# A change to a kernel

A Trainium2 kernel in Tile for eight cores. Each change is traced through the code before it is run; then its result is given, and at the end why.

## The inputs

From the reference program:

~~~python
kernel_name = 'mk_metaformer_d1_conv_nhwc128_9d13c5'
~~~

The reference program's inputs, by name, type and shape, before any split over the cores:

~~~text
x: bfloat16 [4, 256, 128, 128]
L0_conv_wq: bfloat16 [256, 256]
L0_conv_wk: bfloat16 [256, 256]
L0_conv_wv: bfloat16 [256, 256]
L0_conv_wo: bfloat16 [256, 256]
L0_conv_rq: bfloat16 [16, 16, 128, 128]
L0_conv_rk: bfloat16 [16, 16, 128, 128]
L0_conv_rv: bfloat16 [16, 16, 128, 128]
L0_conv_Gq: bfloat16 [16, 1, 1, 1]
L0_conv_Gk: bfloat16 [16, 1, 1, 1]
L0_conv_Gv1: bfloat16 [16, 1, 1, 1]
L0_conv_Gv2: bfloat16 [16, 1, 1, 1]
L0_ffn_gate_w: bfloat16 [64, 128]
L0_ffn_gate_b: bfloat16 [64]
L0_ffn_weight1: bfloat16 [64, 129, 512]
L0_ffn_weight2: bfloat16 [64, 513, 128]
~~~

## The kernel

This version passes the check below. Parts that the changes do not touch are left out, as marked.

~~~python
import concourse.bass as bass
from concourse import mybir
from concourse.masks import make_identity
dt = mybir.dt
AF = mybir.ActivationFunctionType
ALU = mybir.AluOpType
AX = mybir.AxisListType
GROUPS = [list(range(8))]
CORES = ("core_a", "core_b", "hbm")
def input_shard_spec():
    return {
        "x": (None, None, CORES, None),
        "L0_conv_rq": (None, CORES, None, None),
        "L0_conv_rk": (None, CORES, None, None),
        "L0_conv_rv": (None, CORES, None, None),
        "L0_conv_Gq": (CORES, None, None, None),
        "L0_conv_Gk": (CORES, None, None, None),
        "L0_ffn_weight1": (CORES, None, None),
        "L0_ffn_weight2": (CORES, None, None),
    }
def kernel(tc, ins, outs):
    nc = tc.nc
# ... lines 23 to 25 left out
    ACT, DVE, POOL, PE, SP = nc.scalar, nc.vector, nc.gpsimd, nc.tensor, nc.sync
    QK = 2 * 32 * 1024
    VV = 128 * 384
    SLOT = QK + VV
    snd = [nc.dram_tensor(f"snd{n}", [8, SLOT], bf16) for n in range(8)]
    rcv = [nc.dram_tensor(f"rcv{n}", [8, SLOT], bf16) for n in range(8)]
    abd = [nc.dram_tensor(f"abd{k}", [8, 128, 512], bf16) for k in range(8)]
    crd = [nc.dram_tensor(f"crd{n}", [8, 128, 20], f32) for n in range(4)]
    ord_ = [nc.dram_tensor(f"ord{n}", [8, 8, 128], f32) for n in range(4)]
    def coll(stream, out_ap, in_ap, rearrange=None, repeat=None, ns=15000):
        with tc.collective(replica_groups=GROUPS, shared_outs=[out_ap], sems=1, stream=stream) as cc:
            (recv,) = cc.sems
            inc = cc.remote_dma_broadcast_einops(out_ap, in_ap, remote_sem=recv, rearrange=rearrange, repeat=repeat)
            cc.wait_inc(recv, inc, acquire=[out_ap], expected_ns=ns)
    from contextlib import ExitStack
    top = ExitStack()
    cst = top.enter_context(tc.sbuf_pool(name="cst", bufs=1))
    ident = cst.tile([128, 128], bf16, name="ident")
# ... lines 44 to 47 left out
    wk = main.enter_context(tc.sbuf_pool(name="wk", bufs=1))
    ps = main.enter_context(tc.psum_pool(name="ps", bufs=1))
    def WK(tag, bufs, shape, dtype):
        return wk.tile(shape, dtype, tag=tag, bufs=bufs, name=tag)
    def SM(shape, dtype, name):
        return wk.tile(shape, dtype, tag="sm_" + name, bufs=1 if name == "st" else 2, name=name)
    def MISC(shape, dtype, name):
        return ps.tile(shape, dtype, tag="misc", bufs=2, name=name)
    def ACC(name):
        return ps.tile([128, 512], f32, tag="acc", bufs=2, name=name)
    def XT(u):
        n, gb = u // 2, u % 2
        xt = WK("xt", 1, [128, 2, 8, 128], bf16)
        SP.dma_start(xt[:], x[n, :, 8 * gb:8 * gb + 8, :].rearrange("(k p) g j -> p k g j", p=128)
                     if False else x[n, :, :, :].rearrange("(k p) g j -> p k g j", p=128)[:, :, 8 * gb:8 * gb + 8, :])
        return xt
    xts = {0: XT(0)}
    wT = {}
    for nm in ("wq", "wk", "wv", "wo"):
        raw = WK("tt", 1, [128, 2, 256], bf16) if nm in ("wq", "wv") else WK("xr", 1, [128, 2, 256], bf16)
        SP.dma_start(raw[:], ins["L0_conv_" + nm][:, :].rearrange("(m p) c -> p m c", p=128))
        wt = cst.tile([128, 2, 256], bf16, name=nm + "T")
        for kh in range(2):
            pt = MISC([128, 2, 128], bf16, "pt")
            for m in range(2):
                PE.transpose(pt[:, m, :], raw[:, m, kh * 128:(kh + 1) * 128], ident[:])
            DVE.tensor_copy(wt[:, kh, :], pt[:].rearrange("p a b -> p (a b)"))
        wT[nm] = wt
    gv1 = cst.tile([128, 16], f32, name="gv1")
    gv1b = cst.tile([128, 16], bf16, name="gv1b")
    SP.dma_start(gv1b[:], ins["L0_conv_Gv1"][:, :, :, :].rearrange("a b c d -> (a b c d)").partition_broadcast(128))
    DVE.tensor_copy(gv1[:], gv1b[:])
    vs = big.tile([128, 8, 8, 48], bf16, name="vs")
    POOL.memset(vs[:, :, :, 16:32], 0.0)
    def ln_params(st, rows, eps, neg):
        m2 = SM([128, rows], f32, f"m2{rows}")
        df = SM([128, rows], f32, f"df{rows}")
        var = SM([128, rows], f32, f"var{rows}")
        rs = SM([128, rows], f32, f"rs{rows}")
        DVE.tensor_tensor(m2[:], st[:, :, 1], st[:, :, 4], ALU.add)
        DVE.tensor_tensor(df[:], st[:, :, 1], st[:, :, 4], ALU.subtract)
        DVE.tensor_tensor(var[:], st[:, :, 2], st[:, :, 5], ALU.add)
        DVE.tensor_tensor(df[:], df[:], df[:], ALU.mult)
        DVE.tensor_scalar(df[:], df[:], 0.25, eps, op0=ALU.mult, op1=ALU.add)
        DVE.scalar_tensor_tensor(var[:], var[:], 1.0 / 128, df[:], op0=ALU.mult, op1=ALU.add)
        ACT.activation(rs[:], var[:], AF.Ln)
        ACT.activation(rs[:], rs[:], AF.Exp, scale=-0.5)
        if neg:
            DVE.scalar_tensor_tensor(m2[:], m2[:], -0.5, rs[:], op0=ALU.mult, op1=ALU.mult)
        else:
            DVE.tensor_scalar(m2[:], m2[:], 0.5, None, op0=ALU.mult)
        return m2, rs
    def pre(u):
        n, gb = u // 2, u % 2
        xt = xts[u]
        v3 = xt[:].rearrange("p k g j -> p (k g) j")
        st = SM([128, 16, 6], f32, "st16")
        for r in range(16):
            DVE.bn_stats(st[:, r, :], v3[:, r, :])
            if r % 4 == 3:
                yield
        mean, rs = ln_params(st, 16, 1e-6, False)
        yield
        for r in range(16):
            DVE.tensor_scalar(v3[:, r, :], v3[:, r, :], mean[:, r:r + 1], rs[:, r:r + 1], op0=ALU.subtract, op1=ALU.mult)
            if r % 4 == 3:
                yield
        for m in range(2):
            for qk in range(2):
                qs = WK("qs", 2, [128, 4, 8, 32], bf16)
                wt = wT["wq" if qk == 0 else "wk"]
                for ck in range(2):
                    pq = MISC([128, 4, 4, 32], f32, "pq")
                    for kh in range(2):
                        PE.matmul(pq[:].rearrange("p a b c -> p (a b c)"), wt[:, kh, m * 128:(m + 1) * 128],
                                  xt[:, kh, 4 * ck:4 * ck + 4, :].rearrange("p a b -> p (a b)"), start=kh == 0, stop=kh == 1)
                    ACT.activation(qs[:, :, 4 * ck:4 * ck + 4, :], pq[:].rearrange("p g a b -> p a g b"), AF.Copy)
                    if ck == 1:
                        d = snd[u][4 * m:4 * m + 4, qk * 32768:(qk + 1) * 32768].rearrange("d (c f) -> d c f", c=32)
                        ACT.dma_start(d, qs[:].rearrange("p a b c -> p (a b c)"))
                    yield
        for g2 in range(4):
            pv = MISC([128, 2, 256], f32, "pv")
            for gg in range(2):
                for kh in range(2):
                    PE.matmul(pv[:, gg, :], xt[:, kh, 2 * g2 + gg, :], wT["wv"][:, kh, :], start=kh == 0, stop=kh == 1)
            for gg in range(2):
                o = vs[:, :, 2 * g2 + gg, :].rearrange("w d (h c) -> w d h c", c=16)[:, :, 0:3:2, :]
                i0 = pv[:, gg, :].rearrange("w (d h c) -> w d h c", d=8, h=2)
                i1 = gv1[:].rearrange("w (d h) -> w d h", h=2).unsqueeze(3).to_broadcast([128, 8, 2, 16])
                DVE.tensor_tensor(o, i0, i1, ALU.mult)
            yield
        POOL.dma_start(snd[u][:, QK:].rearrange("d (w f) -> w d f", w=128), vs[:].rearrange("w d g c -> w d (g c)"))
        coll("qkv", rcv[u][:, :].flatten(), snd[u][:, :].flatten(), rearrange="R (S c) -> S (R c)")
        yield
    def run(g):
        for _ in g:
            pass
    run(pre(0))
    xts[1] = XT(1)
    gsc_b = cst.tile([128, 2], bf16, name="gsc_b")
    gsc = cst.tile([128, 2], f32, name="gsc")
    for blk in range(8):
        g = ins["L0_conv_Gq"] if blk % 2 == 0 else ins["L0_conv_Gk"]
        ACT.dma_start(gsc_b[16 * blk:16 * blk + 16, :], g[:, :, :, :].rearrange("a b c d -> (a b c d)").partition_broadcast(16))
    DVE.tensor_copy(gsc[:], gsc_b[:])
    Tb = []
    for k in range(2):
        t1 = big.tile([128, 4, 4, 8, 32], bf16, tag=f"T1_{k}", bufs=1, name=f"T1_{k}")
        t2 = big.tile([128, 2, 2, 4, 8, 32], bf16, tag=f"T2_{k}", bufs=1, name=f"T2_{k}")
# ... lines 158 to 160 left out
    Rh = [big.tile([128, 2, 32, 128], bf16, tag=f"R{h}", bufs=1, name=f"R{h}") for h in range(2)]
    for h in range(2):
        for rt in range(2):
# ... lines 164 to 171 left out
    for h in range(2):
        DVE.tensor_scalar(Rh[h][:], Rh[h][:], gsc[:, h:h + 1], None, op0=ALU.mult)
    run(pre(1))
    xts[2] = XT(2)
    gv2b = cst.tile([128, 1], bf16, name="gv2b")
    gv2 = cst.tile([128, 1], f32, name="gv2")
    ACT.dma_start(gv2b[:], ins["L0_conv_Gv2"][:, 0, 0, :].unsqueeze(1).to_broadcast([16, 8, 1]))
    DVE.tensor_copy(gv2[:], gv2b[:])
    rvT = big.tile([128, 128, 48], bf16, name="rvT")
    POOL.memset(rvT[:, :, 16:32], 0.0)
    for h in range(2):
        rvr = WK("tt", 1, [128, 16, 128], bf16)
        ACT.dma_start(
            rvr[:].rearrange("p a b -> p (a b)"),
            ins["L0_conv_rv"][:, h, :, :].rearrange("c (jh jl) w -> c jh (jl w)", jh=8),
        )
# ... lines 188 to 198 left out
    gwT = cst.tile([128, 64], bf16, name="gwT")
    gwr = cst.tile([64, 128], bf16, name="gwr")
# ... lines 201 to 204 left out
    gbb = cst.tile([128, 1], bf16, name="gbb")
    gb_ = cst.tile([128, 1], f32, name="gb_")
# ... lines 207 to 209 left out
    pm16 = cst.tile([128, 1], f32, name="pm16")
    POOL.memset(pm16[0:64, :], 0.0)
    POOL.memset(pm16[64:128, :], 16.0)
    vts, K1s, Es, ABs, lgs = {}, {}, {}, {}, {}
    def load_v(u):
        vt = big.tile([128, 8, 8, 48], bf16, tag="vt", bufs=1, name="vt")
        SP.dma_start(vt[:].rearrange("w s g c -> w s (g c)"), rcv[u][:, QK:].rearrange("s (w f) -> w s f", w=128))
        vts[u] = vt
    def loads(k):
        u, h = k // 2, k % 2
        rq = rcv[u][:, :QK].rearrange("s (k c f) -> s k c f", k=2, c=32)
        T1, T2 = Tb[k % 2]
        K1 = big.tile([128, 8, 128], bf16, tag="K1", bufs=2, name="K1")
        K1r = WK("K1r", 1, [128, 4, 8, 32], bf16)
        SP.dma_start(K1r[:].rearrange("p a b c -> p (a b c)"), rq[:, 1, 16 * h:16 * h + 16, :])
        K1s[k] = (K1, K1r)
        for i in range(8):
            SP.dma_start(
                T1[16 * i:16 * i + 16, i % 4, :, :, :].rearrange("p a b c -> p (a b c)"), rq[i, 0, 16 * h:16 * h + 16, :])
        for rt in range(2):
            for jin in range(2):
                for qk in range(2):
                    p0 = 64 * rt + 32 * jin + 16 * qk
                    for jp in range(2):
                        f0 = (2 * jp + jin) * 256
                        SP.dma_start(
                            T2[p0:p0 + 16, jp, jin, :, :, :].rearrange("p i g j -> p i (g j)"),
                            rq[4 * rt:4 * rt + 4, qk, 16 * h:16 * h + 16, f0:f0 + 256].rearrange("i c f -> c i f"),
                        )
    def k1copy(k):
        K1, K1r = K1s[k]
        DVE.tensor_copy(K1[:].rearrange("p g (a b) -> p a g b", a=4), K1r[:])
    nbs = {}
    def scores(k, jgb):
        h = k % 2
        T1, T2 = Tb[k % 2]
        K1 = K1s[k][0]
        if jgb == 0:
            Es[k] = big.tile([128, 8, 2, 16, 32], bf16, tag="E", bufs=3, name="E")
            nbs[k] = SM([128, 1], f32, "nb")
        E, nb = Es[k], nbs[k]
        sc = ps.tile([128, 2, 512], f32, tag="sc", bufs=2, name="sc")
        for g in range(8):
            for rt in range(2):
                r0 = 64 * rt
                PE.matmul(
                    sc[:, rt, :].rearrange("w (a b i g) -> w a b i g", a=4, b=4, i=4)[:, :, :, :, g],
                    K1[r0:r0 + 64, g, :],
                    T1[r0:r0 + 64, :, :, g, 4 * jgb:4 * jgb + 4].rearrange("p i a b -> p a b i"),
                    start=g == 0, stop=False, skip_group_check=True,
                )
        for jp in range(2):
            for jg in range(4):
                for rt in range(2):
                    r0 = 64 * rt
                    PE.matmul(
                        sc[:, rt, :].rearrange("w (a b i) -> w a b i", a=4, b=4)[:, 2 * jp:2 * jp + 2, jg, :],
                        Rh[h][r0:r0 + 64, jp, 4 * jgb + jg, :],
                        T2[r0:r0 + 64, jp, :, :, :, 4 * jgb + jg].rearrange("p a i g -> p a (i g)"),
                        start=False, stop=jp == 1 and jg == 3, skip_group_check=True,
                    )
        if jgb == 0:
            mx = SM([128, 1], f32, "mx")
            DVE.tensor_reduce(mx[:], sc[:].rearrange("w a b -> w (a b)"), axis=AX.X, op=ALU.max)
            DVE.tensor_scalar(nb[:], mx[:], -1.0 / 16, 12.0, op0=ALU.mult, op1=ALU.add)
        ACT.activation(E[:, jgb, :, :, :].rearrange("w a b c -> w (a b c)"), sc[:].rearrange("w a b -> w (a b)"),
                       AF.Exp, bias=nb[:], scale=1.0 / 16)
    def znorm(k):
        E = Es[k]
        rz = SM([128, 2, 32], f32, "rz")
        rzb = SM([128, 2, 32], bf16, "rzb")
        for rt in range(2):
            pz = ACC("pz")
            for jgb in range(8):
                PE.matmul(pz[:], ident[:], E[:, jgb, rt, :, :].rearrange("w a b -> w (a b)"), start=jgb == 0, stop=jgb == 7)
            DVE.tensor_reduce(rz[:, rt, :], pz[:].rearrange("w (a i) -> w i a", a=16), axis=AX.X, op=ALU.add)
        DVE.reciprocal(rz[:], rz[:])
        DVE.tensor_copy(rzb[:], rz[:])
        for rt in range(2):
            DVE.tensor_tensor(E[:, :, rt, :, :], E[:, :, rt, :, :],
                              rzb[:, rt, :].unsqueeze(1).unsqueeze(1).to_broadcast([128, 8, 16, 32]), ALU.mult)
    def ab_tile(u, q):
        vt = vts[u]
        E2 = (Es[2 * u], Es[2 * u + 1])
        if q == 0:
            ABs[u] = WK("ab", 1, [128, 8, 512], bf16)
        AB = ABs[u]
# ... lines 297 to 314 left out
        else:
            jc = q - 4
            pb = ACC("pb")
            for h in range(2):
                for jl in range(8):
                    jg = 8 * jc + jl
                    for jq in range(4):
# ... lines 322 to 327 left out
                        )
            ABC(AB[:, :, 256:512].rearrange("p i (j g) -> p i j g", g=8)[:, :, 8 * jc:8 * jc + 8, :],
                pb[:].rearrange("p (j i g) -> p i j g", j=8, i=8))
        if q == 7:
            coll("ab", abd[u][:, :, :], AB[:], rearrange="R P S F -> S R P F", ns=12000)
    abc_n = [0]
    def ABC(o, i):
        abc_n[0] += 1
        if abc_n[0] % 2:
            ACT.activation(o, i, AF.Copy)
        else:
            DVE.tensor_copy(o, i)
    txq = []
    outq = []
    def tx_piece(n, gb, m, gh, tb):
        tr = WK("tr", 2, [128, 8, 4, 128], bf16)
        coll("t", tr[:], tb[:, 4 * gh:4 * gh + 4, :], repeat="R p g j -> S p R g j")
        ov = out[n, m * 128:(m + 1) * 128, :, :].rearrange("p (r q) j -> p r q j", r=8)[:, :, 8 * gb + 4 * gh:8 * gb + 4 * gh + 4, :]
        outq.append((ov, tr))
    def tx():
        if txq:
            tx_piece(*txq.pop(0))
        if len(outq) > 1 or (outq and not txq):
            ov, tr = outq.pop(0)
            SP.dma_start(ov, tr[:])
    def post(u):
        n, gb = u // 2, u % 2
        if gb == 0:
            lgs[n] = big.tile([128, 2048], f32, tag="lg", bufs=1, name="lg")
        lg = lgs[n]
        def ldx(m):
            xr = WK("xr", 1, [128, 8, 128], bf16)
            SP.dma_start(xr[:], x[n, m * 128:(m + 1) * 128, 8 * gb:8 * gb + 8, :])
            return xr
        xr = ldx(0)
        ABr = WK("ab", 1, [128, 2, 4, 512], bf16)
        for k in range(2):
            for s4 in range(4):
                SP.dma_start(ABr[32 * s4:32 * s4 + 32, k, :, :],
                             abd[u][4 * k + s4, :, :].rearrange("(t c) f -> c t f", t=4))
        yield
        def wo(m, gh, tt, tb, st):
            pw = MISC([128, 4, 128], f32, "pw")
            PE.matmul(pw[:].rearrange("p a b -> p (a b)"), ident[:], xr[:, 4 * gh:4 * gh + 4, :].rearrange("p a b -> p (a b)"),
                      start=True, stop=False)
            for k in range(2):
                PE.matmul(pw[:], wT["wo"][:, k, m * 128:(m + 1) * 128], ABr[:, k, :, gh * 128:(gh + 1) * 128], start=False, stop=False)
            for k in range(2):
                PE.matmul(
                    pw[:].rearrange("p g (q j) -> p g q j", q=4), wT["wo"][:, k, m * 128:(m + 1) * 128],
                    ABr[:, k, :, 256:512].rearrange("p q (j g) -> p g q j", g=8)[:, 4 * gh:4 * gh + 4, :, :],
                    start=False, stop=k == 1)
            ACT.activation(tt[:, 4 * gh:4 * gh + 4, :], pw[:], AF.Copy)
            ACT.activation(tb[:, 4 * gh:4 * gh + 4, :], pw[:], AF.Copy)
            for r in range(4):
                DVE.bn_stats(st[:, 4 * gh + r, :], pw[:, r, :])
        def apply(m, tt, tb, st):
            nm, rs = ln_params(st, 8, 1e-5, True)
            ln = WK("ln", 2, [128, 8, 128], bf16)
            for r in range(8):
                ACT.activation(ln[:, r, :], tt[:, r, :], AF.Identity, scale=rs[:, r:r + 1], bias=nm[:, r:r + 1])
            for gh in range(2):
                txq.append((n, gb, m, gh, tb))
            return ln
        def gate(m, gq, ln):
            lT = WK("lT", 1, [128, 512], bf16)
            pt = MISC([128, 4, 128], bf16, "pt")
            for a in range(4):
                PE.transpose(pt[:, a, :], ln[:, 4 * gq + a, :], ident[:])
            DVE.tensor_copy(lT[:], pt[:].rearrange("p a b -> p (a b)"))
            return lT
        def gate2(m, gq, lT):
            pl = MISC([128, 512], f32, "pl")
            PE.matmul(pl[64 * m:64 * m + 64, :], gwT[:], lT[:], start=True, stop=True, tile_position=(0, 64 * m))
            c0 = gb * 1024 + gq * 512
            ACT.activation(lg[64 * m:64 * m + 64, c0:c0 + 512], pl[64 * m:64 * m + 64, :], AF.Identity, bias=gb_[64 * m:64 * m + 64, :])
        def bufs_():
            return (WK("tt", 1, [128, 8, 128], f32), WK("tb", 2, [128, 8, 128], bf16), SM([128, 8, 6], f32, "st8"))
        b0 = bufs_()
        wo(0, 0, *b0)
        yield
        wo(0, 1, *b0)
        xr = ldx(1)
        yield
        ln0 = apply(0, *b0)
        yield
        b1 = bufs_()
        wo(1, 0, *b1)
        yield
        wo(1, 1, *b1)
        yield
        ln1 = apply(1, *b1)
        lT = gate(0, 0, ln0)
        yield
        gate2(0, 0, lT)
        lT = gate(0, 1, ln0)
        yield
        gate2(0, 1, lT)
        lT = gate(1, 0, ln1)
        yield
        gate2(1, 0, lT)
        lT = gate(1, 1, ln1)
        yield
        gate2(1, 1, lT)
        yield
    def cand(n):
        lg = lgs[n]
        meta = SM([128, 20], f32, "meta")
        ix = SM([128, 8], dt.uint32, "ix")
        DVE.max(meta[:, 0:8], lg[:])
        DVE.max_index(ix[:], meta[:, 0:8], lg[:])
        ng = SM([128, 1], f32, "ng")
        DVE.tensor_scalar(ng[:], meta[:, 0:1], -1.0, None, op0=ALU.mult)
        se = SM([128, 2], f32, "se")
        for z in range(2):
            junk = WK("qs", 2, [128, 1024], bf16)
            ACT.activation(junk[:], lg[:, 1024 * z:1024 * z + 1024], AF.Exp, bias=ng[:], accum_out=se[:, z:z + 1])
        DVE.tensor_tensor(meta[:, 16:17], se[:, 0:1], se[:, 1:2], ALU.add)
        lo = SM([128, 8], dt.uint32, "lo")
        hi = SM([128, 8], dt.uint32, "hi")
        DVE.tensor_scalar(lo[:], ix[:], 127, None, op0=ALU.bitwise_and)
        DVE.tensor_scalar(hi[:], ix[:], 7, None, op0=ALU.logical_shift_right)
        lof = SM([128, 8], f32, "lof")
        hif = SM([128, 8], f32, "hif")
        DVE.tensor_copy(lof[:], lo[:])
        DVE.tensor_copy(hif[:], hi[:])
        tmp = SM([128, 8], f32, "tmp")
        DVE.tensor_scalar(tmp[:], pm16[:].to_broadcast([128, 8]), 1024.0, None, op0=ALU.mult)
        DVE.tensor_tensor(tmp[:], tmp[:], hif[:], ALU.add)
        DVE.scalar_tensor_tensor(meta[:, 8:16], lof[:], 128.0, tmp[:], op0=ALU.mult, op1=ALU.add)
        DVE.memset(meta[:, 17:20], 0.0)
        coll("cand", crd[n][:, :, :], meta[:], repeat="R p f -> S R p f", ns=8000)
    io = cst.tile([128, 128], f32, name="io")
    POOL.iota(io[:], [[1, 128]], base=0, channel_multiplier=0, allow_small_or_imprecise_dtypes=True)
    toks = cst.tile([128, 4, 4], f32, name="toks")
    prob = cst.tile([128, 4, 4], f32, name="prob")
    lms = {}
    def cand_load(n):
        lm = W[n]["lm"]
        for hf in range(2):
            SP.dma_start(lm[64 * hf:64 * hf + 64, :, :], crd[n][:, :, :].rearrange("r (m e) f -> e (r m) f", m=2))
# ... lines 469 to 496 left out
    W = {}
    def ffn_weights():
        i1, i2 = ins["L0_ffn_weight1"], ins["L0_ffn_weight2"]
        w1 = big.tile([128, 8, 512], bf16, tag="T1_0", bufs=1, name="w1")
        w2 = big.tile([128, 8, 4, 128], bf16, tag="T2_0", bufs=1, name="w2")
        w1b = big.tile([1, 8, 640], bf16, tag="R0", bufs=1, name="w1b")
        SP.dma_start(w1[:], i1[:, 0:128, :].rearrange("e d h -> d e h"))
        for e in range(8):
            SP.dma_start(w2[:, e, :, :], i2[e, 0:512, :].rearrange("(c p) o -> p c o", p=128))
        SP.dma_start(w1b[:, :, 0:512], i1[:, 128:129, :].rearrange("e d h -> d e h"))
        SP.dma_start(w1b[:, :, 512:640], i2[:, 512:513, :].rearrange("e d o -> d e o"))
        W.update(w1=w1, w2=w2, w1b=w1b)
    ones = cst.tile([1, 1], bf16, name="ones")
    DVE.memset(ones[:], 1.0)
    onec = cst.tile([128, 1], bf16, name="onec")
    DVE.memset(onec[:], 1.0)
    pmask = cst.tile([128, 8], bf16, name="pmask")
    pid = nc.vector.partition_id()
    eall = ident[:, 0:64]
    pm2 = cst.tile([128, 64], bf16, name="pm2")
    DVE.tensor_tensor(pm2[:], ident[:, 0:64], ident[:, 64:128], ALU.add)
    DVE.tensor_copy(pmask[:], pm2[:, bass.ds(pid * 8, 8)])
    F = {}
    def fbuf(n):
        return big.tile([128, 4096], bf16, tag="T1_1" if n % 2 == 0 else "T2_1", bufs=1, name=f"fb{n}")
    def consts():
        c = big.tile([128, 8192], bf16, tag="R1", bufs=1, name="fc")
        for n in range(4):
            o = 384 + 1664 * n
            W[n] = dict(
                lm=c[:, o:o + 640].bitcast(f32).rearrange("p (a b) -> p a b", b=20),
                Lc=c[:, o + 640:o + 896].bitcast(f32), Tk=c[:, o + 896:o + 1152].bitcast(f32),
                osb=c[:, o + 1152:o + 1408].bitcast(f32), o8=c[0:8, o + 1408:o + 1664].bitcast(f32))
        idf = c[:, 0:256].bitcast(f32)
        make_identity(nc, idf)
        tri = c[:, 256:384]
        POOL.memset(tri, 1.0)
        POOL.affine_select(tri, tri, pattern=[[1, 128]], compare_op=ALU.is_gt, fill=0.0, base=0, channel_multiplier=-1)
        W.update(idf=idf, tri=tri)
    def rows_of(n):
        return out[:, :, :, :].rearrange("n o i j -> (n o i) j")
# ... lines 538 to 540 left out
        F[n] = dict(fb=fb, Tr=Tr)
# ... lines 542 to 564 left out
        F[n].update(eq=eq, sii=sii)
    def f1b(n):
        fb, Tr = F[n]["fb"], F[n]["Tr"]
        st = SM([128, 4, 6], f32, "st4")
        for c in range(4):
            DVE.bn_stats(st[:, c, :], Tr[:, c, :])
        mean, rs = ln_params(st, 4, 1e-5, False)
# ... lines 572 to 582 left out
        w1, w2, w1b = W["w1"], W["w2"], W["w1b"]
# ... lines 584 to 593 left out
        po = ACC("po")
# ... lines 595 to 606 left out
    def f2(n):
# ... lines 608 to 614 left out
        pr = ACC("pr")
# ... lines 616 to 620 left out
        for d in range(4):
            POOL.indirect_dma_start(
                out=rows_of(n), out_offset=bass.IndirectOffsetOnAxis(ap=sii[:, d:d + 1], axis=0),
                in_=orow[:, d, :], in_offset=None, bounds_check=131071, oob_is_err=False)
    E_ = mybir.EngineType
    with tc.manual_schedule(engines={E_.PE, E_.Activation, E_.DVE, E_.SP, E_.Pool}):
        def step(g, c=1):
            for _ in range(c):
                if g is not None:
                    next(g, None)
        load_v(0)
        loads(0)
        k1copy(0)
        loads(1)
        k1copy(1)
        pr = po = None
        for k in range(16):
            u, h = k // 2, k % 2
            for jgb in range(8):
                scores(k, jgb)
                if jgb == 1 and k > 0:
                    znorm(k - 1)
                if h == 0:
                    if u > 0 and 3 <= jgb <= 6:
                        ab_tile(u - 1, 2 * jgb - 6)
                        ab_tile(u - 1, 2 * jgb - 5)
                    if jgb == 0 and u + 2 < 8:
                        pr = pre(u + 2)
                    if jgb in (0, 2):
                        step(po, 1)
                    if jgb in (1, 3, 4, 5):
                        step(po, 1)
                    if jgb == 6:
                        run(po) if po is not None else None
                        po = None
                    if jgb in (3, 4, 5, 6):
                        step(pr, 2)
                    if jgb == 7:
                        step(pr, 2)
                        if u > 0:
                            load_v(u)
                else:
                    if jgb < 4:
                        step(pr, 2)
                    elif jgb < 6:
                        step(pr, 2)
                    if jgb == 6:
                        run(pr) if pr is not None else None
                        pr = None
                    if jgb == 4 and u >= 3 and u % 2 == 1:
                        cand((u - 3) // 2)
                    if k == 15 and jgb == 0:
                        ffn_weights()
                    if jgb == 5 and u > 0:
                        po = post(u - 1)
                        step(po)
                    if jgb in (6, 7):
                        step(po)
                    if jgb == 7 and u + 3 < 8:
                        xts[u + 3] = XT(u + 3)
                if jgb % 4 == 2:
                    tx()
            if k + 2 < 16:
                loads(k + 2)
                k1copy(k + 2)
        run(po)
        znorm(15)
        while txq or outq:
            tx()
        consts()
        for n in range(3):
            cand_load(n)
        for q in range(8):
            ab_tile(7, q)
        po = post(7)
        step(po)
# ... lines 697 to 700 left out
        run(po)
        while txq or outq:
            tx()
        cand(3)
        f2(0)
# ... lines 706 to 718 left out
~~~

## The check

Each version is built for the chip and then run in the instruction-level simulator with its race detector on. The run must end, and the outputs must be finite and agree with the reference within bounds. A version can fail by a data race, a semaphore race, a deadlock, NaN or inf, wrong values, a read of memory that it has not written, or a refusal by the build. The simulator fills memory that was never written with NaN and refuses most reads of bytes that still belong to an earlier tile. Tile gives a tile its slot at its first write; tiles of one tag take their slots in the order in which the code first writes them, while other ready work may be reordered; a deadlock over slots is found when the kernel is built.

## Change 1, to the kernel above

~~~diff
--- before.py
+++ after.py
@@ -29,13 +29,13 @@
     SLOT = QK + VV
     snd = [nc.dram_tensor(f"snd{n}", [8, SLOT], bf16) for n in range(8)]
     rcv = [nc.dram_tensor(f"rcv{n}", [8, SLOT], bf16) for n in range(8)]
-    abd = [nc.dram_tensor(f"abd{k}", [8, 128, 512], bf16) for k in range(8)]
+    abd = [nc.dram_tensor(f"abd{k}", [4, 8, 32, 512], bf16) for k in range(8)]
     crd = [nc.dram_tensor(f"crd{n}", [8, 128, 20], f32) for n in range(4)]
     ord_ = [nc.dram_tensor(f"ord{n}", [8, 8, 128], f32) for n in range(4)]
-    def coll(stream, out_ap, in_ap, rearrange=None, repeat=None, ns=15000):
+    def coll(stream, out_ap, in_ap, rearrange=None, repeat=None, ns=15000, sizes=None):
         with tc.collective(replica_groups=GROUPS, shared_outs=[out_ap], sems=1, stream=stream) as cc:
             (recv,) = cc.sems
-            inc = cc.remote_dma_broadcast_einops(out_ap, in_ap, remote_sem=recv, rearrange=rearrange, repeat=repeat)
+            inc = cc.remote_dma_broadcast_einops(out_ap, in_ap, remote_sem=recv, rearrange=rearrange, repeat=repeat, sizes=sizes)
             cc.wait_inc(recv, inc, acquire=[out_ap], expected_ns=ns)
     from contextlib import ExitStack
     top = ExitStack()
@@ -55,23 +55,27 @@
         return ps.tile(shape, dtype, tag="misc", bufs=2, name=name)
     def ACC(name):
         return ps.tile([128, 512], f32, tag="acc", bufs=2, name=name)
-    def XT(u):
+    def XT(u, eng=None):
         n, gb = u // 2, u % 2
-        xt = WK("xt", 1, [128, 2, 8, 128], bf16)
-        SP.dma_start(xt[:], x[n, :, 8 * gb:8 * gb + 8, :].rearrange("(k p) g j -> p k g j", p=128)
-                     if False else x[n, :, :, :].rearrange("(k p) g j -> p k g j", p=128)[:, :, 8 * gb:8 * gb + 8, :])
+        xt = WK("xt", 2, [128, 2, 8, 128], bf16)
+        (eng or ACT).dma_start(xt[:], x[n, :, :, :].rearrange("(k p) g j -> p k g j", p=128)[:, :, 8 * gb:8 * gb + 8, :])
         return xt
-    xts = {0: XT(0)}
+    xts = {0: XT(0, SP)}
     wT = {}
     for nm in ("wq", "wk", "wv", "wo"):
-        raw = WK("tt", 1, [128, 2, 256], bf16) if nm in ("wq", "wv") else WK("xr", 1, [128, 2, 256], bf16)
+        raw = WK("qs", 2, [128, 2, 256], bf16)
         SP.dma_start(raw[:], ins["L0_conv_" + nm][:, :].rearrange("(m p) c -> p m c", p=128))
         wt = cst.tile([128, 2, 256], bf16, name=nm + "T")
         for kh in range(2):
             pt = MISC([128, 2, 128], bf16, "pt")
             for m in range(2):
                 PE.transpose(pt[:, m, :], raw[:, m, kh * 128:(kh + 1) * 128], ident[:])
-            DVE.tensor_copy(wt[:, kh, :], pt[:].rearrange("p a b -> p (a b)"))
+            if nm in ("wq", "wk"):
+                for m in range(2):
+                    DVE.tensor_copy(wt[:, kh, m * 128:(m + 1) * 128].rearrange("p (h d c) -> p h d c", h=2, d=4),
+                                    pt[:, m, :].rearrange("p (d h c) -> p h d c", d=4, h=2))
+            else:
+                DVE.tensor_copy(wt[:, kh, :], pt[:].rearrange("p a b -> p (a b)"))
         wT[nm] = wt
     gv1 = cst.tile([128, 16], f32, name="gv1")
     gv1b = cst.tile([128, 16], bf16, name="gv1b")
@@ -97,54 +101,66 @@
         else:
             DVE.tensor_scalar(m2[:], m2[:], 0.5, None, op0=ALU.mult)
         return m2, rs
-    def pre(u):
-        n, gb = u // 2, u % 2
+    PS = {}
+    def pre_stats(u, part):
+        v3 = xts[u][:].rearrange("p k g j -> p (k g) j")
+        if part == 0:
+            PS[u] = dict(st=SM([128, 16, 6], f32, "st16"))
+        st = PS[u]["st"]
+        for r in range(8 * part, 8 * part + 8):
+            DVE.bn_stats(st[:, r, :], v3[:, r, :])
+        if part == 1:
+            PS[u]["mr"] = ln_params(st, 16, 1e-6, False)
+    def pre_apply(u, part):
+        v3 = xts[u][:].rearrange("p k g j -> p (k g) j")
+        mean, rs = PS[u]["mr"]
+        for r in range(8 * part, 8 * part + 8):
+            DVE.tensor_scalar(v3[:, r, :], v3[:, r, :], mean[:, r:r + 1], rs[:, r:r + 1], op0=ALU.subtract, op1=ALU.mult)
+    def pre_conv(u, idx):
+        m, qk, ck = idx // 4, idx // 2 % 2, idx % 2
         xt = xts[u]
-        v3 = xt[:].rearrange("p k g j -> p (k g) j")
-        st = SM([128, 16, 6], f32, "st16")
-        for r in range(16):
-            DVE.bn_stats(st[:, r, :], v3[:, r, :])
-            if r % 4 == 3:
-                yield
-        mean, rs = ln_params(st, 16, 1e-6, False)
-        yield
-        for r in range(16):
-            DVE.tensor_scalar(v3[:, r, :], v3[:, r, :], mean[:, r:r + 1], rs[:, r:r + 1], op0=ALU.subtract, op1=ALU.mult)
-            if r % 4 == 3:
-                yield
-        for m in range(2):
-            for qk in range(2):
-                qs = WK("qs", 2, [128, 4, 8, 32], bf16)
-                wt = wT["wq" if qk == 0 else "wk"]
-                for ck in range(2):
-                    pq = MISC([128, 4, 4, 32], f32, "pq")
-                    for kh in range(2):
-                        PE.matmul(pq[:].rearrange("p a b c -> p (a b c)"), wt[:, kh, m * 128:(m + 1) * 128],
-                                  xt[:, kh, 4 * ck:4 * ck + 4, :].rearrange("p a b -> p (a b)"), start=kh == 0, stop=kh == 1)
-                    ACT.activation(qs[:, :, 4 * ck:4 * ck + 4, :], pq[:].rearrange("p g a b -> p a g b"), AF.Copy)
-                    if ck == 1:
-                        d = snd[u][4 * m:4 * m + 4, qk * 32768:(qk + 1) * 32768].rearrange("d (c f) -> d c f", c=32)
-                        ACT.dma_start(d, qs[:].rearrange("p a b c -> p (a b c)"))
-                    yield
-        for g2 in range(4):
-            pv = MISC([128, 2, 256], f32, "pv")
-            for gg in range(2):
-                for kh in range(2):
-                    PE.matmul(pv[:, gg, :], xt[:, kh, 2 * g2 + gg, :], wT["wv"][:, kh, :], start=kh == 0, stop=kh == 1)
-            for gg in range(2):
-                o = vs[:, :, 2 * g2 + gg, :].rearrange("w d (h c) -> w d h c", c=16)[:, :, 0:3:2, :]
-                i0 = pv[:, gg, :].rearrange("w (d h c) -> w d h c", d=8, h=2)
-                i1 = gv1[:].rearrange("w (d h) -> w d h", h=2).unsqueeze(3).to_broadcast([128, 8, 2, 16])
-                DVE.tensor_tensor(o, i0, i1, ALU.mult)
-            yield
+        if ck == 0:
+            PS[u]["qs"] = WK("qs", 2, [128, 4, 8, 32], bf16)
+        qs = PS[u]["qs"]
+        wt = wT["wq" if qk == 0 else "wk"]
+        pq = MISC([128, 4, 4, 32], f32, "pq")
+        for kh in range(2):
+            PE.matmul(pq[:].rearrange("p a b c -> p (a b c)"), wt[:, kh, m * 128:(m + 1) * 128],
+                      xt[:, kh, 4 * ck:4 * ck + 4, :].rearrange("p a b -> p (a b)"), start=kh == 0, stop=kh == 1)
+        ACT.activation(qs[:, :, 4 * ck:4 * ck + 4, :], pq[:].rearrange("p g a b -> p a g b"), AF.Copy)
+        if ck == 1:
+            for h in range(2):
+                o = h * 32768 + qk * 16384
+                d = snd[u][4 * m:4 * m + 4, o:o + 16384].rearrange("d (c f) -> d c f", c=16)
+                POOL.dma_start(d, qs[64 * h:64 * h + 64, :, :, :].rearrange("p a b c -> p (a b c)"))
+    def pre_v(u, g2):
+        xt = xts[u]
+        pv = MISC([128, 2, 256], f32, "pv")
+        for gg in range(2):
+            for kh in range(2):
+                PE.matmul(pv[:, gg, :], xt[:, kh, 2 * g2 + gg, :], wT["wv"][:, kh, :], start=kh == 0, stop=kh == 1)
+        for gg in range(2):
+            o = vs[:, :, 2 * g2 + gg, :].rearrange("w d (h c) -> w d h c", c=16)[:, :, 0:3:2, :]
+            i0 = pv[:, gg, :].rearrange("w (d h c) -> w d h c", d=8, h=2)
+            i1 = gv1[:].rearrange("w (d h) -> w d h", h=2).unsqueeze(3).to_broadcast([128, 8, 2, 16])
+            DVE.tensor_tensor(o, i0, i1, ALU.mult)
+    def pre_send(u):
         POOL.dma_start(snd[u][:, QK:].rearrange("d (w f) -> w d f", w=128), vs[:].rearrange("w d g c -> w d (g c)"))
         coll("qkv", rcv[u][:, :].flatten(), snd[u][:, :].flatten(), rearrange="R (S c) -> S (R c)")
-        yield
-    def run(g):
-        for _ in g:
-            pass
-    run(pre(0))
-    xts[1] = XT(1)
+    def pre_ln(u):
+        for part in range(2):
+            pre_stats(u, part)
+        for part in range(2):
+            pre_apply(u, part)
+    def pre_all(u):
+        pre_ln(u)
+        for i in range(8):
+            pre_conv(u, i)
+        for i in range(4):
+            pre_v(u, i)
+        pre_send(u)
+    pre_all(0)
+    xts[1] = XT(1, SP)
     gsc_b = cst.tile([128, 2], bf16, name="gsc_b")
     gsc = cst.tile([128, 2], f32, name="gsc")
     for blk in range(8):
@@ -171,16 +187,17 @@
                     )
     for h in range(2):
         DVE.tensor_scalar(Rh[h][:], Rh[h][:], gsc[:, h:h + 1], None, op0=ALU.mult)
-    run(pre(1))
-    xts[2] = XT(2)
+    pre_all(1)
+    xts[2] = XT(2, SP)
+    pre_ln(2)
     gv2b = cst.tile([128, 1], bf16, name="gv2b")
     gv2 = cst.tile([128, 1], f32, name="gv2")
     ACT.dma_start(gv2b[:], ins["L0_conv_Gv2"][:, 0, 0, :].unsqueeze(1).to_broadcast([16, 8, 1]))
     DVE.tensor_copy(gv2[:], gv2b[:])
     rvT = big.tile([128, 128, 48], bf16, name="rvT")
     POOL.memset(rvT[:, :, 16:32], 0.0)
-    for h in range(2):
-        rvr = WK("tt", 1, [128, 16, 128], bf16)
+    def rv_setup(h):
+        rvr = WK("xt", 2, [128, 16, 128], bf16)
         ACT.dma_start(
             rvr[:].rearrange("p a b -> p (a b)"),
             ins["L0_conv_rv"][:, h, :, :].rearrange("c (jh jl) w -> c jh (jl w)", jh=8),
@@ -217,25 +234,26 @@
         vts[u] = vt
     def loads(k):
         u, h = k // 2, k % 2
-        rq = rcv[u][:, :QK].rearrange("s (k c f) -> s k c f", k=2, c=32)
+        rq = rcv[u][:, h * 32768:(h + 1) * 32768]
         T1, T2 = Tb[k % 2]
         K1 = big.tile([128, 8, 128], bf16, tag="K1", bufs=2, name="K1")
         K1r = WK("K1r", 1, [128, 4, 8, 32], bf16)
-        SP.dma_start(K1r[:].rearrange("p a b c -> p (a b c)"), rq[:, 1, 16 * h:16 * h + 16, :])
+        SP.dma_start(K1r[:].rearrange("p a b c -> p (a b c)"), rq[:, 16384:].rearrange("s (c f) -> s c f", c=16))
         K1s[k] = (K1, K1r)
         for i in range(8):
             SP.dma_start(
-                T1[16 * i:16 * i + 16, i % 4, :, :, :].rearrange("p a b c -> p (a b c)"), rq[i, 0, 16 * h:16 * h + 16, :])
+                T1[16 * i:16 * i + 16, i % 4, :, :, :].rearrange("p a b c -> p (a b c)"),
+                rq[i, 0:16384].rearrange("(c f) -> c f", c=16))
+        rt2 = rq.rearrange("i (q f) -> q i f", q=32)
         for rt in range(2):
             for jin in range(2):
-                for qk in range(2):
-                    p0 = 64 * rt + 32 * jin + 16 * qk
-                    for jp in range(2):
-                        f0 = (2 * jp + jin) * 256
-                        SP.dma_start(
-                            T2[p0:p0 + 16, jp, jin, :, :, :].rearrange("p i g j -> p i (g j)"),
-                            rq[4 * rt:4 * rt + 4, qk, 16 * h:16 * h + 16, f0:f0 + 256].rearrange("i c f -> c i f"),
-                        )
+                p0 = 64 * rt + 32 * jin
+                for jp in range(2):
+                    f0 = (2 * jp + jin) * 256
+                    SP.dma_start(
+                        T2[p0:p0 + 32, jp, jin, :, :, :].rearrange("p i g j -> p i (g j)"),
+                        rt2[:, 4 * rt:4 * rt + 4, f0:f0 + 256],
+                    )
     def k1copy(k):
         K1, K1r = K1s[k]
         DVE.tensor_copy(K1[:].rearrange("p g (a b) -> p a g b", a=4), K1r[:])
@@ -274,7 +292,8 @@
             DVE.tensor_scalar(nb[:], mx[:], -1.0 / 16, 12.0, op0=ALU.mult, op1=ALU.add)
         ACT.activation(E[:, jgb, :, :, :].rearrange("w a b c -> w (a b c)"), sc[:].rearrange("w a b -> w (a b)"),
                        AF.Exp, bias=nb[:], scale=1.0 / 16)
-    def znorm(k):
+    rzs = {}
+    def zsum(k):
         E = Es[k]
         rz = SM([128, 2, 32], f32, "rz")
         rzb = SM([128, 2, 32], bf16, "rzb")
@@ -285,9 +304,11 @@
             DVE.tensor_reduce(rz[:, rt, :], pz[:].rearrange("w (a i) -> w i a", a=16), axis=AX.X, op=ALU.add)
         DVE.reciprocal(rz[:], rz[:])
         DVE.tensor_copy(rzb[:], rz[:])
-        for rt in range(2):
-            DVE.tensor_tensor(E[:, :, rt, :, :], E[:, :, rt, :, :],
-                              rzb[:, rt, :].unsqueeze(1).unsqueeze(1).to_broadcast([128, 8, 16, 32]), ALU.mult)
+        rzs[k] = rzb
+    def norm(k, rt):
+        E = Es[k]
+        DVE.tensor_tensor(E[:, :, rt, :, :], E[:, :, rt, :, :],
+                          rzs[k][:, rt, :].unsqueeze(1).unsqueeze(1).to_broadcast([128, 8, 16, 32]), ALU.mult)
     def ab_tile(u, q):
         vt = vts[u]
         E2 = (Es[2 * u], Es[2 * u + 1])
@@ -329,7 +350,7 @@
             ABC(AB[:, :, 256:512].rearrange("p i (j g) -> p i j g", g=8)[:, :, 8 * jc:8 * jc + 8, :],
                 pb[:].rearrange("p (j i g) -> p i j g", j=8, i=8))
         if q == 7:
-            coll("ab", abd[u][:, :, :], AB[:], rearrange="R P S F -> S R P F", ns=12000)
+            coll("ab", abd[u][:, :, :, :], AB[:], rearrange="R (t c) S F -> S t R c F", ns=12000, sizes={"t": 4})
     abc_n = [0]
     def ABC(o, i):
         abc_n[0] += 1
@@ -350,86 +371,67 @@
         if len(outq) > 1 or (outq and not txq):
             ov, tr = outq.pop(0)
             SP.dma_start(ov, tr[:])
-    def post(u):
+    P = {}
+    def ldx(u, m):
+        n, gb = u // 2, u % 2
+        xr = WK("xr", 1, [128, 8, 128], bf16)
+        ACT.dma_start(xr[:], x[n, m * 128:(m + 1) * 128, 8 * gb:8 * gb + 8, :])
+        P[u]["xr"] = xr
+    def post_load(u):
         n, gb = u // 2, u % 2
         if gb == 0:
             lgs[n] = big.tile([128, 2048], f32, tag="lg", bufs=1, name="lg")
-        lg = lgs[n]
-        def ldx(m):
-            xr = WK("xr", 1, [128, 8, 128], bf16)
-            SP.dma_start(xr[:], x[n, m * 128:(m + 1) * 128, 8 * gb:8 * gb + 8, :])
-            return xr
-        xr = ldx(0)
+        P[u] = {}
+        ldx(u, 0)
         ABr = WK("ab", 1, [128, 2, 4, 512], bf16)
         for k in range(2):
-            for s4 in range(4):
-                SP.dma_start(ABr[32 * s4:32 * s4 + 32, k, :, :],
-                             abd[u][4 * k + s4, :, :].rearrange("(t c) f -> c t f", t=4))
-        yield
-        def wo(m, gh, tt, tb, st):
-            pw = MISC([128, 4, 128], f32, "pw")
-            PE.matmul(pw[:].rearrange("p a b -> p (a b)"), ident[:], xr[:, 4 * gh:4 * gh + 4, :].rearrange("p a b -> p (a b)"),
-                      start=True, stop=False)
-            for k in range(2):
-                PE.matmul(pw[:], wT["wo"][:, k, m * 128:(m + 1) * 128], ABr[:, k, :, gh * 128:(gh + 1) * 128], start=False, stop=False)
-            for k in range(2):
-                PE.matmul(
-                    pw[:].rearrange("p g (q j) -> p g q j", q=4), wT["wo"][:, k, m * 128:(m + 1) * 128],
-                    ABr[:, k, :, 256:512].rearrange("p q (j g) -> p g q j", g=8)[:, 4 * gh:4 * gh + 4, :, :],
-                    start=False, stop=k == 1)
-            ACT.activation(tt[:, 4 * gh:4 * gh + 4, :], pw[:], AF.Copy)
-            ACT.activation(tb[:, 4 * gh:4 * gh + 4, :], pw[:], AF.Copy)
-            for r in range(4):
-                DVE.bn_stats(st[:, 4 * gh + r, :], pw[:, r, :])
-        def apply(m, tt, tb, st):
-            nm, rs = ln_params(st, 8, 1e-5, True)
-            ln = WK("ln", 2, [128, 8, 128], bf16)
-            for r in range(8):
-                ACT.activation(ln[:, r, :], tt[:, r, :], AF.Identity, scale=rs[:, r:r + 1], bias=nm[:, r:r + 1])
-            for gh in range(2):
-                txq.append((n, gb, m, gh, tb))
-            return ln
-        def gate(m, gq, ln):
-            lT = WK("lT", 1, [128, 512], bf16)
-            pt = MISC([128, 4, 128], bf16, "pt")
-            for a in range(4):
-                PE.transpose(pt[:, a, :], ln[:, 4 * gq + a, :], ident[:])
-            DVE.tensor_copy(lT[:], pt[:].rearrange("p a b -> p (a b)"))
-            return lT
-        def gate2(m, gq, lT):
-            pl = MISC([128, 512], f32, "pl")
-            PE.matmul(pl[64 * m:64 * m + 64, :], gwT[:], lT[:], start=True, stop=True, tile_position=(0, 64 * m))
-            c0 = gb * 1024 + gq * 512
-            ACT.activation(lg[64 * m:64 * m + 64, c0:c0 + 512], pl[64 * m:64 * m + 64, :], AF.Identity, bias=gb_[64 * m:64 * m + 64, :])
-        def bufs_():
-            return (WK("tt", 1, [128, 8, 128], f32), WK("tb", 2, [128, 8, 128], bf16), SM([128, 8, 6], f32, "st8"))
-        b0 = bufs_()
-        wo(0, 0, *b0)
-        yield
-        wo(0, 1, *b0)
-        xr = ldx(1)
-        yield
-        ln0 = apply(0, *b0)
-        yield
-        b1 = bufs_()
-        wo(1, 0, *b1)
-        yield
-        wo(1, 1, *b1)
-        yield
-        ln1 = apply(1, *b1)
-        lT = gate(0, 0, ln0)
-        yield
-        gate2(0, 0, lT)
-        lT = gate(0, 1, ln0)
-        yield
-        gate2(0, 1, lT)
-        lT = gate(1, 0, ln1)
-        yield
-        gate2(1, 0, lT)
-        lT = gate(1, 1, ln1)
-        yield
-        gate2(1, 1, lT)
-        yield
+            ACT.dma_start(ABr[:, k, :, :], abd[u][:, 4 * k:4 * k + 4, :, :].rearrange("t s c f -> (s c) t f"))
+        P[u]["ab"] = ABr
+    def wo(u, m, gh):
+        p = P[u]
+        if gh == 0:
+            p[m] = WK("tb", 2, [128, 8, 128], bf16)
+        xr, ABr, tb = p["xr"], p["ab"], p[m]
+        pw = MISC([128, 4, 128], f32, "pw")
+        PE.matmul(pw[:].rearrange("p a b -> p (a b)"), ident[:], xr[:, 4 * gh:4 * gh + 4, :].rearrange("p a b -> p (a b)"),
+                  start=True, stop=False)
+        for k in range(2):
+            PE.matmul(pw[:], wT["wo"][:, k, m * 128:(m + 1) * 128], ABr[:, k, :, gh * 128:(gh + 1) * 128], start=False, stop=False)
+        for k in range(2):
+            PE.matmul(
+                pw[:].rearrange("p g (q j) -> p g q j", q=4), wT["wo"][:, k, m * 128:(m + 1) * 128],
+                ABr[:, k, :, 256:512].rearrange("p q (j g) -> p g q j", g=8)[:, 4 * gh:4 * gh + 4, :, :],
+                start=False, stop=k == 1)
+        ACT.activation(tb[:, 4 * gh:4 * gh + 4, :], pw[:], AF.Copy)
+        if gh == 1 and m == 0:
+            ldx(u, 1)
+        txq.append((u // 2, u % 2, m, gh, tb))
+    def pstats(u, m):
+        st = SM([128, 8, 6], f32, "st8")
+        for r in range(8):
+            DVE.bn_stats(st[:, r, :], P[u][m][:, r, :])
+        P[u][("mr", m)] = ln_params(st, 8, 1e-5, True)
+    def papply(u, m):
+        nm, rs = P[u][("mr", m)]
+        ln = WK("ln", 2, [128, 8, 128], bf16)
+        for r in range(8):
+            ACT.activation(ln[:, r, :], P[u][m][:, r, :], AF.Identity, scale=rs[:, r:r + 1], bias=nm[:, r:r + 1])
+        P[u][("ln", m)] = ln
+    def gate(u, m, gq):
+        ln = P[u][("ln", m)]
+        lT = WK("lT", 1, [128, 512], bf16)
+        pt = MISC([128, 4, 128], bf16, "pt")
+        for a in range(4):
+            PE.transpose(pt[:, a, :], ln[:, 4 * gq + a, :], ident[:])
+        DVE.tensor_copy(lT[:], pt[:].rearrange("p a b -> p (a b)"))
+        P[u][("lT", m, gq)] = lT
+    def gate2(u, m, gq):
+        lg = lgs[u // 2]
+        lT = P[u][("lT", m, gq)]
+        pl = MISC([128, 512], f32, "pl")
+        PE.matmul(pl[64 * m:64 * m + 64, :], gwT[:], lT[:], start=True, stop=True, tile_position=(0, 64 * m))
+        c0 = (u % 2) * 1024 + gq * 512
+        ACT.activation(lg[64 * m:64 * m + 64, c0:c0 + 512], pl[64 * m:64 * m + 64, :], AF.Identity, bias=gb_[64 * m:64 * m + 64, :])
     def cand(n):
         lg = lgs[n]
         meta = SM([128, 20], f32, "meta")
@@ -624,81 +626,128 @@
                 in_=orow[:, d, :], in_offset=None, bounds_check=131071, oob_is_err=False)
     E_ = mybir.EngineType
     with tc.manual_schedule(engines={E_.PE, E_.Activation, E_.DVE, E_.SP, E_.Pool}):
-        def step(g, c=1):
-            for _ in range(c):
-                if g is not None:
-                    next(g, None)
         load_v(0)
         loads(0)
         k1copy(0)
         loads(1)
         k1copy(1)
-        pr = po = None
-        for k in range(16):
-            u, h = k // 2, k % 2
-            for jgb in range(8):
-                scores(k, jgb)
-                if jgb == 1 and k > 0:
-                    znorm(k - 1)
-                if h == 0:
-                    if u > 0 and 3 <= jgb <= 6:
-                        ab_tile(u - 1, 2 * jgb - 6)
-                        ab_tile(u - 1, 2 * jgb - 5)
-                    if jgb == 0 and u + 2 < 8:
-                        pr = pre(u + 2)
-                    if jgb in (0, 2):
-                        step(po, 1)
-                    if jgb in (1, 3, 4, 5):
-                        step(po, 1)
-                    if jgb == 6:
-                        run(po) if po is not None else None
-                        po = None
-                    if jgb in (3, 4, 5, 6):
-                        step(pr, 2)
-                    if jgb == 7:
-                        step(pr, 2)
-                        if u > 0:
-                            load_v(u)
-                else:
-                    if jgb < 4:
-                        step(pr, 2)
-                    elif jgb < 6:
-                        step(pr, 2)
-                    if jgb == 6:
-                        run(pr) if pr is not None else None
-                        pr = None
-                    if jgb == 4 and u >= 3 and u % 2 == 1:
+        def slot(u, s):
+            k = 2 * u + s // 8
+            w2, w3 = u + 2, u + 3
+            if s in (0, 8) and k > 0:
+                zsum(k - 1)
+            if u == 0:
+                if s in (4, 8):
+                    rv_setup(s // 8)
+            if s == 0 and u > 1:
+                wo(u - 2, 0, 1)
+            if s in (1, 2):
+                if k > 0:
+                    norm(k - 1, s - 1)
+                if u > 1:
+                    wo(u - 2, 1, s - 1)
+            if s in (1, 2, 3) and w2 < 8:
+                for i in ((0, 1), (2, 3, 4), (5, 6, 7))[s - 1]:
+                    pre_conv(w2, i)
+            if 4 <= s <= 7 and u > 0:
+                ab_tile(u - 1, 2 * s - 8)
+                ab_tile(u - 1, 2 * s - 7)
+            if u > 1:
+                if s == 3:
+                    pstats(u - 2, 0)
+                if s == 4:
+                    pstats(u - 2, 1)
+                if s == 5:
+                    papply(u - 2, 0)
+                if s == 7:
+                    papply(u - 2, 1)
+                if s == 9:
+                    gate(u - 2, 0, 0)
+                if s == 10:
+                    gate2(u - 2, 0, 0)
+                    gate(u - 2, 0, 1)
+                if s == 11:
+                    gate2(u - 2, 0, 1)
+                    gate(u - 2, 1, 0)
+                if s == 12:
+                    gate2(u - 2, 1, 0)
+                    gate(u - 2, 1, 1)
+                if s == 13:
+                    gate2(u - 2, 1, 1)
+                    if u % 2 == 1:
                         cand((u - 3) // 2)
-                    if k == 15 and jgb == 0:
-                        ffn_weights()
-                    if jgb == 5 and u > 0:
-                        po = post(u - 1)
-                        step(po)
-                    if jgb in (6, 7):
-                        step(po)
-                    if jgb == 7 and u + 3 < 8:
-                        xts[u + 3] = XT(u + 3)
-                if jgb % 4 == 2:
-                    tx()
-            if k + 2 < 16:
-                loads(k + 2)
-                k1copy(k + 2)
-        run(po)
-        znorm(15)
+            if w2 < 8 and s in (9, 10):
+                pre_v(w2, 2 * s - 18)
+                pre_v(w2, 2 * s - 17)
+                if s == 10:
+                    pre_send(w2)
+            if w3 < 8:
+                if s == 8:
+                    xts[w3] = XT(w3)
+                if s in (11, 12):
+                    pre_stats(w3, s - 11)
+                if s in (13, 14):
+                    pre_apply(w3, s - 13)
+            if s in (11, 12):
+                norm(k - 1, s - 11)
+            if s in (2, 5, 8, 11):
+                tx()
+            if s == 13 and u > 0:
+                post_load(u - 1)
+            if s == 15 and u > 0:
+                wo(u - 1, 0, 0)
+            if s == 7 and u > 0:
+                load_v(u)
+        for u in range(8):
+            for s in range(16):
+                k = 2 * u + s // 8
+                if u == 7 and s == 8:
+                    ffn_weights()
+                scores(k, s % 8)
+                slot(u, s)
+                if s % 8 == 7 and k + 2 < 16:
+                    loads(k + 2)
+                    k1copy(k + 2)
+        def finish_post(u, first):
+            for m, gh in ((0, 0), (0, 1), (1, 0), (1, 1)):
+                if (m, gh) != (0, 0) or first:
+                    wo(u, m, gh)
+                if gh == 1:
+                    pstats(u, m)
+                    papply(u, m)
+            for m in range(2):
+                for gq in range(2):
+                    gate(u, m, gq)
+                    gate2(u, m, gq)
+        zsum(15)
+        norm(15, 0)
+        norm(15, 1)
+        wo(6, 0, 1)
+        wo(6, 1, 0)
+        wo(6, 1, 1)
+        for q in range(8):
+            ab_tile(7, q)
+            if q == 1:
+                pstats(6, 0)
+                papply(6, 0)
+            if q == 3:
+                pstats(6, 1)
+                papply(6, 1)
+        post_load(7)
+        for m in range(2):
+            for gq in range(2):
+                gate(6, m, gq)
+                gate2(6, m, gq)
         while txq or outq:
             tx()
         consts()
         for n in range(3):
             cand_load(n)
-        for q in range(8):
-            ab_tile(7, q)
-        po = post(7)
-        step(po)
         for n in range(2):
             merge(n)
             f1a(n)
             f1b(n)
-        run(po)
+        finish_post(7, True)
         while txq or outq:
             tx()
         cand(3)
~~~

### Trace

1. Hunks in order.
 - `abd` becomes `[4, 8, 32, 512]`; `coll` gains `sizes`.
 - `XT` takes tag `xt` with two slots and a queue argument; weight staging moves to tag `qs`; the `wq`/`wk` columns are permuted.
 - `pre` splits into `pre_stats`, `pre_apply`, `pre_conv`, `pre_v`, `pre_send`; `snd` gets an h-major layout.
 - `rv_setup` stages in `xt` and moves inside the manual schedule.
 - `loads` reads the new layout and merges the T2 DMAs over q and k.
 - `znorm` splits into `zsum` and `norm`; the `ab` collective changes layout.
 - `post` becomes `post_load`, `wo`, `pstats`, `papply`, `gate`, `gate2`; tag `tt` goes.
 - `slot(u, s)` replaces the driver, and the tail is reordered.

2. Permuted columns. Source column in block m is d*32+h*16+c; the copy writes h*64+d*16+c. The matmul output, hence `qs`, has that partition order. `qs[64 * h:64 * h + 64]` is therefore (d c), sent to `snd[u][4*m + d, h*32768 + qk*16384 + c*1024 + f]`. Sample h=1, d=2, c=3: partition 99 holds old column 83. Right channel. The copy's input is bf16 PSUM and its output SBUF, and VectorE may read PSUM at any dtype.

3. Does the reader agree? `rq` starts at h*32768. K is `rq[:, 16384:]` as (c f) with 16 rows of 1024, giving partitions s*16+c. T1 takes the first 16384. `rt2` has q=32, f=1024, so q = 16*qk+c. Old T2 partition was 64rt+32jin+16qk+c; new is p0+q, equal. For rt=1, jin=1: partitions 96 to 127, sources 4 to 7, f0 256 or 768. The 65536-element split covers both h halves, all written by four `pre_conv` pairs: m 0/1 × qk 0/1.

4. `abd`. Old element: abd[R, t*32+c, F]. New: abd[t, R, c, F]. The load `"t s c f -> (s c) t f"` merges s (stride 32*512=16384) with c (stride 512), so it is one dim, and partition 32*s4+c, free t, f matches the old four DMAs. On the send side (t c) splits the SBUF partitions of AB. The Trainium skill's SBUF page says partitions come from dim 0 alone. Does t become a second partition-stepping dim? For a fixed S, t*32+c runs over 0 to 127 in order, one mergeable dim; the destination alone needs t and c apart. How the builder emits it is not printed; it remains a residual doubt, not a fault.

5. Tag `xt`, two slots of 4096 bytes. First writes: xt0, xt1, xt2, rvr0 (u=0, s=4), rvr1 (s=8), xt3 (s=8). At s=4 xt2 is live until `pre_v(2)` at s=10; xt1 is finished, so rvr0 takes its slot. rvr1 needs rvr0 drained; its readers are in the same `rv_setup` body (partly left out). xt3 follows rvr1. If slots rotated strictly, rvr1 would wait for xt2, read only at s=9/10, and ACT would hang. Tile's scheduler allocates from a free pool, so the freed slot serves. For u≥1, XT(u+3) at s=8 meets xt(u+2), live to s=10, and the slot of xt(u+1), finished one u earlier. No cycle.

6. Is `rvT` ready? Its h=0,1 parts come at u=0, s=4 and s=8; the first `ab_tile(0)` is at u=1, s=4. Written before.

7. E has three slots. `zsum(2u-1)` at s=0, `norm` at s=1,2; `zsum(2u)` at s=8, `norm` at s=11,12. `ab_tile(u-1)` at s=4 to 7 reads E(2u-2), E(2u-1), both normalised. E(2u) is the third. E(2u+1) is first written at s=8, after q=7. Tail: `zsum(15)`, both norms, then `ab_tile(7)`. `rzb` has two slots and each is consumed before the second following `zsum`.

8. Tag `ab`, one slot. AB(u-1) is written at s=4 to 7 and sent at q==7; ABr(u-1) at s=13; its last `wo` is at u+1, s=2; AB(u) starts at s=4. Tail: `wo(6,1,1)` precedes `ab_tile(7, 0)`, then `post_load(7)`. Single `xr`: `ldx(u,1)` is issued after the two m=0 `wo` calls; `ldx(u+1,0)` comes after both m=1 calls.

9. Tags `tb` and `tr`, two slots each. Could `tb` block? Pushes for u-2: (0,0) at preceding s=15, then s=0,1,2. `tx` runs at s=2,5,8,11, after `wo` in the slot, so all four pieces go before the next s=15. `papply` finishes at s=7. `tr`: s=2 gives a, retained; s=5 gives b and issues a's output; s=8 takes a's slot and outputs b; s=11 takes b's slot and outputs c; d remains for the next u. No request precedes its release. Tail: u=5 pieces are gone by u=7, s=11, so tb(6,1) fits; the drain loop frees tb(6) before `wo(7)`.

10. LayerNorm temporaries. `pstats` at s=3 and 4 make two `m28`/`rs8` pairs; `papply` at s=5 and 7 consume them. `m216` is applied at s=13,14 before being replaced. `ln` has two slots, gated through s=12; `lT` has one, each `gate2` preceding the next `gate`. Gates fill `lg`; `cand((u-3)//2)` at odd u, s=13 follows the last `gate2`, and `post_load` allocates the next `lg` after it. u=3 gives 0, u=7 gives 2; `cand(3)` follows `finish_post(7, True)`.

11. Numeric change. `pstats` and `papply` now read bf16 `tb`, where statistics came from fp32 PSUM and application from fp32 `tt`. One more rounding, about 2^-9 relative, enters logits. `ln` was already bf16 before gating, so the same scale of noise existed. Could a token selection flip? Nearby logits could swap; bounds are unknown. This is the main value doubt.

12. Order and space. `ffn_weights()` at u=7, s=8 overwrites T1_0, T2_0, R0; k=14 was their last reader and ended at s=7. `consts()` takes R1 after k=15. `load_v(u)` follows `ab_tile(u-1)` in s=7. `loads(4)` at u=1, s=7 needs rcv[2], sent at u=0, s=10. `xt` grows 4096 bytes while `tt` (8*128*4 = 4096) goes: net nil. Waits all point to earlier code, ACT's `post_load` DMA included: its collective is issued at s=7, loaded at s=13.

13. `f1a` of images 0 and 1 reads `out` (partly left out); all pieces up to u=6 are drained before `merge`, so these images are written.

14. Weighing: layouts, slots and reads before write all closed. The riskiest new access is the `abd` exchange, closed by `"t s c f -> (s c) t f"` matching the send; the builder's handling of the partition split and the extra rounding in gating are the remaining doubts. The forecast is a pass.

Verdict before the run: it passes the check (chance of passing: 75 in 100).

### Result

The version passed the check.

## Why change 1 passed

A near version deadlocked:

~~~text
concourse.bass_interp.DeadlockException: Deadlock detected!
Tile ab_11011 (needed by I-11045, InstActivation from kernel.py::358) is waiting for a slot of tag 'ab' (without tag= or offset=, a tile's tag is its name) of pool 'wk' (bufs=1); all of that tag's slots are held by ab_10930.
Tile pa_11080 (needed by I-11081, InstMatmult from kernel.py::328) is waiting for a slot of tag 'acc' of pool 'ps' (bufs=2); all of that tag's slots are held by pa_11012, pa_11046.
If the tiles on a line above must be live at the same time, raise bufs= for their tag or give some of them another tag.
[cut]
~~~

From that version to this one:

~~~diff
--- before.py
+++ after.py
@@ -744,6 +744,4 @@
         for n in range(3):
             cand_load(n)
-        for q in range(8):
-            ab_tile(7, q)
         for n in range(2):
             merge(n)
~~~

The easiest place to break was tag `ab`, which has one slot shared by `ABs[u] = WK("ab", 1, [128, 8, 512], bf16)` and `ABr = WK("ab", 1, [128, 2, 4, 512], bf16)`. Each tenant must be finished before the next is first written. In this version's tail, `wo(6, 1, 1)` reads ABr of u=6 for the last time, then the loop over `ab_tile(7, q)` fills AB and its q==7 collective sends it, then `post_load(7)` loads ABr. No further AB follows before `finish_post(7, True)` reads that ABr.

The near version differs only by a second `for q in range(8): ab_tile(7, q)` after `cand_load(n)`. That asks for a new AB while ABr of u=7 still waits for its `wo` calls in `finish_post`, which come later in program order under `manual_schedule`. The message fits: `ab_11011`, needed by an InstActivation (likely the `ABC` copy), waits for a slot held by `ab_10930`, likely ABr of u=7. The accumulators `pa_11012` and `pa_11046` then stay held behind the stalled copies, so `pa_11080` on PE waits as well.

The one-slot bound comes from the code; the wait and its holder from the message. The change deletes the old loop when it moves it ahead of `post_load(7)`.

On a chip. No chip run of this version is shown, and a pass in the simulator leaves that open.

The trace in hindsight. Step 8 decided it: it orders "`wo(6,1,1)` precedes `ab_tile(7, 0)`, then `post_load(7)`" on the single slot. It does not say that the old loop after `cand_load` is gone, which is what the near version turns on.

Step 5 is false in "xt2, read only at s=9/10": `pre_ln(2)` reads it before the schedule, and `pre_conv(2, i)` at s=1, 2 and 3 of u=0; s=10 is the last read. Its conclusion stands.

The pass settles, for this check, the `(t c)` split in step 4 and the extra rounding in step 11. Steps 5, 6 and 13 rested partly on left-out lines: the `rv_setup` body, `ab_tile`, and the reads in `f1a`.

To carry over. When a block that fills a one-slot tag is moved ahead of another user of that tag, check that its old call is gone and that the later tenant's last read comes before any further request for the slot.
